# A change to a kernel

A Trainium2 kernel in raw Bass. Each change is traced through the code before it is run; then its result is given, and at the end why.

## The inputs

The reference program's inputs, by name, type and shape:

~~~text
L0_attn_x: float32 [16, 256, 128]
L0_attn_wq: float32 [128, 128]
L0_attn_bq: float32 [128]
L0_attn_wk: float32 [128, 128]
L0_attn_bk: float32 [128]
L0_attn_wv: float32 [128, 128]
L0_attn_bv: float32 [128]
L0_attn_wo: float32 [128, 128]
L0_attn_bo: float32 [128]
L0_attn_wi1: float32 [64, 128]
L0_attn_bi1: float32 [64]
L0_attn_wi2: float32 [1, 64]
L0_attn_bi2: float32 [1]
L0_ffn_wg: float32 [128, 8]
L0_ffn_w1: float32 [8, 128, 256]
L0_ffn_w3: float32 [8, 128, 256]
L0_ffn_w2: float32 [8, 256, 128]
L1_attn_w_qkv: float32 [128, 3072]
L1_attn_w_out: float32 [1024, 128]
L1_ffn_gate_w: float32 [8, 128]
L1_ffn_w_up: float32 [8, 256, 128]
L1_ffn_w_down: float32 [8, 128, 256]
L1_ffn_expert_bias: float32 [8]
L2_attn_Wq: float32 [128, 128]
L2_attn_Wk: float32 [128, 128]
L2_attn_Wv: float32 [128, 128]
L2_attn_Wqkv: float32 [384, 128]
L2_attn_bqkv: float32 [384]
L2_attn_Wop: float32 [32, 128]
L2_attn_W2: float32 [1, 32]
L2_attn_b2: float32 [1]
L2_ffn_w1_w: float32 [512, 128]
L2_ffn_w1_s: float32 [512]
L2_ffn_w2_w: float32 [512, 128]
L2_ffn_w2_s: float32 [512]
L2_ffn_h1_w: float32 [512, 512]
L2_ffn_h1_s: float32 [512]
L2_ffn_h2_w: float32 [512, 512]
L2_ffn_h2_s: float32 [512]
L2_ffn_w3_w: float32 [128, 512]
L2_ffn_w3_s: float32 [128]
L3_attn_Wq: float32 [128, 1024]
L3_attn_Wk: float32 [128, 1024]
L3_attn_Wv: float32 [128, 1024]
L3_attn_Wo: float32 [1024, 128]
L3_attn_bo: float32 [128]
L3_ffn_kernel: float32 [128, 128]
L3_ffn_bias: float32 [128]
L3_ffn_a: float32 [128, 16]
L3_ffn_b: float32 [16, 128]
~~~

## The kernel

This version passes the check below. Parts that the changes do not touch are left out, as marked.

~~~python
import numpy as np
import concourse.bass as bass
from concourse import mybir
from contextlib import ExitStack
B, S, D = 16, 256, 128
TILES = B * S // 128
PASSES = B // 2
H0, HD0 = 16, 8
KEEP = int(S * 0.3)
E0, CAP, HID0 = 8, 512, 256
ROW = D + E0
HEADS, HD = 16, 64
E1, HID1 = 8, 256
# ... lines 14 to 36 left out
def width(pack):
    return sum(n for _, n in PACKS[pack])
# ... lines 39 to 48 left out
def program(nc, ins, out):
    F32, BF16, U32, I32 = mybir.dt.float32, mybir.dt.bfloat16, mybir.dt.uint32, mybir.dt.int32
    ALU, ACT, AX = mybir.AluOpType, mybir.ActivationFunctionType, mybir.AxisListType.X
    ctx = ExitStack()
    with ctx:
        address = {}
        def sb(name, cols, dt=F32):
            made = ctx.enter_context(nc.sbuf_tensor(name, [128, cols], dt))
            if dt == F32:
                address[name] = nc.sbuf_base - 4 * cols
            return made
        def rounded(name, array, start, *shape):
            n = int(np.prod(shape))
            v = nc.alloc_sbuf_tensor_at(name, [128, n], mybir.dt.float32r, offset=address[array] + 4 * start, align_bytes=4)[:, :]
            return v.rearrange("p (a b) -> p a b", b=shape[1]) if len(shape) == 2 else v
# ... lines 64 to 73 left out
        def sem(name):
            return ctx.enter_context(nc.semaphore(name))
        def views(region, pack):
            got, at = {}, 0
            for name, n in PACKS[pack]:
                got[name] = region[:, at:at + n]
                at += n
            return got
        x_t = sb("x_sb", (TILES + 4) * D)
        x_sb = x_t[:, :].rearrange("p (t d) -> p t d", d=D)
        regions = {p: sb("w_" + p, width(p)) for p in ("const", "l0", "f0", "l1", "l2")}
        regions["l3"] = regions["f0"]
        W = {p: views(regions[p], p) for p in ("const", "l0", "f0", "l1", "l2", "l3")}
        qk_t = sb("qk", 4 * HEADS * HD)
        qk_raw = {"qk1": qk_t[:, 0:2 * HEADS * HD], "qk3": qk_t[:, 2 * HEADS * HD:]}
        mask1, mask3 = sb("mask1", 384, BF16), sb("mask3", 384, BF16)
# ... lines 90 to 95 stand in the diff
        C = W["const"]
        ident = C["ident"]
        top = [0]
        def carve(*shape):
            n = int(np.prod(shape))
            v = work[:, top[0]:top[0] + n]
            top[0] += n
            assert top[0] <= 19000, top[0]
            if len(shape) == 2:
                v = v.rearrange("p (a b) -> p a b", b=shape[1])
            if len(shape) == 3:
                v = v.rearrange("p (a b c) -> p a b c", b=shape[1], c=shape[2])
            return v
# ... lines 109 to 112 left out
        w_in, w_all = {}, {}
        for packs in LOADS:
            for p in packs:
                w_in[p], w_all[p] = (sem("in_" + "_".join(packs)) if p == packs[0] else w_in[packs[0]]), 16 * len(packs)
        phase_end = sem("phase_end")
        weights_split, qk_rest, weights_rest = sem("weights_split"), sem("qk_rest"), sem("weights_rest")
# ... lines 119 to 125 stand in the diff
            eng.drain().then_inc(phase_end, 1)
            eng.wait_ge(phase_end, 4 * n)
        pe_prog, act_prog, dve_prog, pool_prog, sp_prog = [], [], [], [], []
        def arena(region, cols):
            at = [0]
            def take(*shape):
# ... lines 132 to 134 left out
                assert at[0] <= cols, (at[0], cols)
# ... lines 136 to 144 left out
        u32 = lambda ap: ap.bitcast(U32)
        CT = CAP // 128
        ROUNDS = 15
# ... lines 148 to 150 left out
        top[0] = 0
        xn_all = carve(TILES, D)
        scratch_b = top[0]
# ... lines 154 to 163 stand in the diff
        t_bits, cand, kept3, kept, cnt3 = carve(1), carve(3), carve(3), carve(1), carve(3)
        pos, hi = carve(256), carve(256)
        eq8 = carve(256 * CT).bitcast(BF16).rearrange("p (j a c) -> p j a c", a=2, c=CT)
        lo16 = carve(128).bitcast(BF16).rearrange("p (i b e) -> p i b e", b=B, e=E0)
# ... lines 168 to 174 stand in the diff
        in_l2 = arena(regions["l2"], width("l2"))
        PT0 = in_l2(H0, 256)
        vblk = [in_l2(4, 128) for _ in range(3)]
        qT = [in_l2(256) for _ in range(2)]
        in_qk = arena(qk_t, 4 * HEADS * HD)
        in_l1 = arena(regions["l1"], width("l1"))
# ... lines 181 to 183 left out
        st_all, mv_all = in_l1(TILES, 6), in_l1(TILES, 2)
# ... lines 185 to 200 left out
        x_part = [sem(f"x_in{c}") for c in range(4)]
        ident_in = sem("ident_in")
        g_set, d_set, g_stat, g_agg, g_var, g_pow = sem("g_set"), sem("d_set"), sem("g_stat"), sem("g_agg"), sem("g_var"), sem("g_pow")
        g_xn, g_tr, g_xT, g_lg, g_lgT, g_lgn, g_h, g_hd, g_im, g_row = (sem("g_" + n) for n in (
            "normed", "turned", "turned_out", "logits", "logits_out", "logits_turned", "hidden", "hidden_out", "importance", "importance_out"))
        g_sm, g_ex, g_sct, g_bv = sem("g_softmax"), sem("g_exps"), sem("g_scores_turned"), sem("g_bias")
        g_own, g_ownc, g_xnp, g_id = sem("g_own_turned"), sem("g_own_out"), sem("g_normed_pool"), sem("g_ident16")
        a_order = sem("a_order")
        a_sel, a_A, a_qe, a_xse, a_B, a_kse, a_kb, a_va, a_vbe = (sem("a_" + n) for n in (
            "kept", "queries_kept", "queries_out", "kept_out", "values_keys", "keys_out", "key_blocks", "values_out", "value_blocks"))
        a_s, a_sub, a_exp, a_pt, a_pte, a_o, a_nrm, a_out, a_x, a_bias = (sem("a_" + n) for n in (
            "scores", "shifted", "exps", "turned", "turned_out", "heads", "normed", "output", "added", "biased"))
# ... lines 213 to 218 stand in the diff
            xv = ins["x"].rearrange("b (i p) d -> p (b i) d", p=128)
            sp.dma_start(x_sb[:, 0:8, :], xv[:, 0:8, :]).then_inc(x_part[0], 16)
            sp.dma_start(regions["const"][:, 0:128], ins["const"][:, 0:128]).then_inc(ident_in, 16)
            sp.dma_start(x_sb[:, 8:16, :], xv[:, 8:16, :]).then_inc(x_part[1], 16)
            sp.dma_start(regions["l0"][:, :], ins["l0"]).then_inc(w_in["l0"], 16)
            for c in (2, 3):
                sp.dma_start(x_sb[:, 8 * c:8 * c + 8, :], xv[:, 8 * c:8 * c + 8, :]).then_inc(x_part[c], 16)
            sp.dma_start(regions["const"][:, 128:], ins["const"][:, 128:]).then_inc(w_in["const"], 16)
            sp.dma_start(regions["f0"][:, :], ins["f0"]).then_inc(w_in["f0"], 16)
        def sp_rows(sp):
            sp.wait_ge(g_xn, TILES // 4)
            sp.wait_ge(g_xnp, 4)
            sp.dma_start(rows_v[:, :, 0:D], xn_all[:, :, :]).then_inc(rows_out, 16)
            sp.wait_ge(g_sm, 8)
# ... lines 233 to 238 stand in the diff
            pool.memset(x_sb[:, TILES:, :], 0.0).then_inc(g_set, 1)
            pool.wait_ge(g_set, 3)
            for c in range(4):
# ... lines 242 to 244 left out
                for t in range(8 * c + 5, 8 * c + 8):
                    last = pool.tensor_scalar(xn_all[:, t, :], x_sb[:, t, :], mv_all[:, t, 0:1], rstd_all[:, t:t + 1], ALU.subtract, ALU.mult)
# ... lines 247 to 252 left out
            def value_blocks(c):
                pool.wait_ge(a_va, c + 1)
# ... lines 255 to 257 left out
            def biased(c):
                tt = slice(2 * c, 2 * c + 2)
                pool.tensor_tensor(x_sb[:, tt, :], x_sb[:, tt, :], spread(bo_eff.unsqueeze(1), 2, D), ALU.add).then_inc(a_bias, 1)
            pool.wait_ge(w_in["const"], 16)
# ... lines 262 to 264 left out
            pool.wait_ge(g_xn, TILES // 4)
            for t in range(B):
                if t + 1 < B:
# ... lines 268 to 271 left out
            pool.wait_ge(rows_out, 48)
            for e in range(E0):
                if e >= 3:
# ... lines 275 to 280 stand in the diff
                act.wait_ge(g_tr, h + 1)
                act.activation(xnT_all[:, 512 * h:512 * h + 512], PS[h % 2][:, :], ACT.Copy).then_inc(g_xT, 1)
            def hidden_out(k):
# ... lines 284 to 291 left out
            def logits_out(n):
                act.wait_ge(g_lg, n + 1)
                act.activation(lgT[n], PS[2 + n][:, :], ACT.Copy).then_inc(g_lgT, 1)
            act.wait_ge(ident_in, 16)
            act.activation(ident16[:, :], ident, ACT.Copy).then_inc(g_id, 1)
            act.wait_ge(w_in["l0"], 16)
# ... lines 298 to 315 left out
            def queries_kept_out(c):
                act.wait_ge(a_A, c + 1)
                need(act, a_B, c - 1)
                act.activation(xselT[c % 2], PS[7][:, 256:256 + KEEP], ACT.Copy).then_inc(a_xse, 1)
                need(act, a_s, 2 * (c - 1))
                act.activation(qT[c % 2], PS[7][:, 0:256], ACT.Identity, bias=L["bq"]).then_inc(a_qe, 1)
            def keys_out(c):
# ... lines 323 to 326 left out
                act.activation(vals[c % 2][0:KEEP], PS[7][0:KEEP, 0:128], ACT.Copy).then_inc(a_va, 1)
            def exps(c, q):
                w = P0[c % 2][q]
                act.wait_ge(a_sub, 2 * c + q + 1)
                act.activation(w, w, ACT.Exp, scale=float(1 / np.sqrt(HD0))).then_inc(a_exp, 1)
            def turned_out(c, groups):
                for j in groups:
                    act.wait_ge(a_pt, 8 * c + j + 1)
                    if j == 0:
                        need(act, a_o, c)
                    act.activation(PT0[0:KEEP, 2 * j:2 * j + 2, :].rearrange("p c t -> p (c t)"), PS[4 + j % 2][0:KEEP, :], ACT.Copy).then_inc(a_pte, 1)
# ... lines 338 to 341 left out
            for t in range(B):
                if t + 1 < B:
                    queries_kept_out(t + 1)
                if t:
                    turned_out(t - 1, range(0, 4))
                if t:
                    turned_out(t - 1, range(4, 8))
                if t + 1 < B:
# ... lines 350 to 356 stand in the diff
            def link(ins):
                k[0] += 1
                ins.then_inc(a_order, 1)
                dve.wait_ge(a_order, k[0])
            def normed(c):
                dve.wait_ge(g_pow, c + 1)
                for t in range(8 * c, 8 * c + 5):
                    last = dve.tensor_scalar(xn_all[:, t, :], x_sb[:, t, :], mv_all[:, t, 0:1], rstd_all[:, t:t + 1], ALU.subtract, ALU.mult)
# ... lines 365 to 379 left out
            def shifted(c, q):
# ... lines 381 to 383 left out
                dve.tensor_tensor(P0[c % 2][q].rearrange("p (g h) k -> p g h k", h=GROUP), SCORES,
                                  spread(mx0[q].rearrange("p (g h) -> p g h", h=GROUP).unsqueeze(3), 4, GROUP, KEEP), ALU.subtract).then_inc(a_sub, 1)
# ... lines 386 to 397 left out
            def decide(r):
                if r % 2:
                    dve.wait_ge(a_A, (r + 1) // 2 + 2)
                    dve.wait_ge(a_qe, (r + 1) // 2 + 2)
                else:
                    dve.wait_ge(a_B, r // 2 + 2)
                    dve.wait_ge(a_va, r // 2 + 2)
                link(dve.scalar_tensor_tensor(u32(kept3), PS[7][:, 500:503], CAP - 0.5, u32(C["bits"][:, 3 * r:3 * r + 3]), ALU.is_ge, ALU.mult))
                dve.sem_inc(a_dec, 1)
# ... lines 407 to 462 left out
            def heads_normed(c):
                dve.wait_ge(a_o, c + 1)
                need(dve, a_out, c - 1)
                link(dve.reciprocal(rs, PS[6][:, 256:512]))
                dve.tensor_tensor(oT0[c % 2], PS[6][:, 0:256], rs, ALU.mult).then_inc(a_nrm, 1)
            def added(c):
                tt = slice(2 * c, 2 * c + 2)
                dve.wait_ge(a_out, c + 1)
                dve.wait_ge(a_bias, c + 1)
                dve.tensor_tensor(x_sb[:, tt, :], x_sb[:, tt, :], PS[6][:, 256:512].rearrange("p (t d) -> p t d", d=D), ALU.add).then_inc(a_x, 1)
# ... lines 473 to 498 left out
            for n in range(2):
# ... lines 500 to 504 left out
                dve.tensor_tensor(halves(lg_all, n).rearrange("p (g c) e -> p c g e", c=4), logits, spread(mx.unsqueeze(3), 4, 4, E0),
                                  ALU.subtract).then_inc(g_sm, 1)
# ... lines 507 to 509 left out
            dve.tensor_reduce(sm_all, ex_all, AX, ALU.add).then_inc(g_sm, 1)
# ... lines 511 to 518 left out
            for t in range(B):
                shifted(t, 0)
                if t == 0:
                    dve.wait_ge(g_bv, 2)
                    dve.tensor_tensor(bo_eff, PS[6][:, 256:384], L["bo"], ALU.add).then_inc(g_bv, 1)
# ... lines 524 to 547 left out
                if 2 * t < ROUNDS:
                    decide(2 * t)
                if 2 * t + 1 < ROUNDS:
# ... lines 551 to 553 left out
                if OH_FROM <= t < OH_FROM + 4:
                    list_sum(2 * (t - OH_FROM))
                if t == LIST_STEP + 1:
# ... lines 557 to 566 stand in the diff
                pe.wait_ge(g_xn, h + 1)
                need(pe, g_xnp, (h + 1) // 2)
                need(pe, g_xT, h - 1)
                for n in range(4):
                    last = pe.transpose(PS[h % 2][:, n * 128:(n + 1) * 128], xn_all[:, 4 * h + n, :], ident)
                last.then_inc(g_tr, 1)
# ... lines 573 to 597 left out
            def logits_turned(n):
                pe.wait_ge(g_lgT, n + 1)
                pe.wait_ge(g_xT, TILES // 4)
# ... lines 601 to 667 left out
            def weights_turned(c, groups):
                pe.wait_ge(a_exp, 2 * c + 2)
                for j in groups:
                    need(pe, a_pte, 8 * c + j - 1)
                    if c == LIST_STEP + 1 and j == 0:
                        pe.wait_ge(b_pos, 2)
                    for h in range(2):
                        for q in range(2):
                            last = pe.transpose(PS[4 + j % 2][0:KEEP, h * 256 + q * 128:h * 256 + (q + 1) * 128], P0[c % 2][q][:, 2 * j + h, :], ident)
                    last.then_inc(a_pt, 1)
            def heads(c):
                pe.wait_ge(a_pte, 8 * c + 8)
                pe.wait_ge(a_vbe, c + 1)
                need(pe, a_x, c)
                for n, to in ((0, slice(0, 256)), (1, slice(256, 512))):
                    for j in range(4):
                        for g in range(4):
                            d = slice(32 * g, 32 * g + 32)
                            w = vblk[c % 3][0:KEEP, j, d] if n == 0 else C["vsel"][0:KEEP, j * 128 + 32 * g:j * 128 + 32 * g + 32]
                            last = pe.matmul(PS[6][d, to], w, PT0[0:KEEP, GROUP * g + j, :], start=(j == 0), stop=(j == 3), skip_group_check=True)
                last.then_inc(a_o, 1)
            def output(c):
                pe.wait_ge(a_nrm, c + 1)
                for n in range(2):
                    last = pe.matmul(PS[6][:, 256 + n * 128:256 + (n + 1) * 128], oT0[c % 2][:, n * 128:(n + 1) * 128], L["woT"], start=True, stop=True,
                                     skip_group_check=True)
                last.then_inc(a_out, 1)
            pe.wait_ge(ident_in, 16)
            pe.wait_ge(w_in["l0"], 16)
# ... lines 697 to 717 left out
            pe.wait_ge(w_in["const"], 16)
# ... lines 719 to 722 left out
            for t in range(B):
# ... lines 724 to 740 left out
                if t >= 2:
                    output(t - 2)
                if t:
                    weights_turned(t - 1, range(4, 8))
                if t + 1 < B:
                    values_keys(t + 1)
                if t == LIST_STEP + 1:
                    pe.wait_ge(b_list, 3)
                    pe.wait_ge(a_pte, 8 * t - 1)
                    for n in range(2):
                        last = pe.transpose(PS[4][:, n * 128:(n + 1) * 128], cum[:, n * 128:(n + 1) * 128], ident)
# ... lines 752 to 778 stand in the diff
                    dve.wait_ge(b_tr, e - 1)
                for t in range(CT):
# ... lines 781 to 795 stand in the diff
                    dve.wait_ge(b_up, u + 1)
# ... lines 797 to 833 stand in the diff
                    act.wait_ge(b_up, u + 1)
# ... lines 835 to 846 stand in the diff
                    pe.wait_ge(b_xe, e - 1)
# ... lines 848 to 853 stand in the diff
                    pe.wait_ge(b_y, e - 1)
                for t in range(CT):
                    for c in range(2):
# ... lines 857 to 883 stand in the diff
        def attention(name, layer, qk, mask, pack, phase, last_layer):
            L = W[pack]
            moe = not last_layer
            F = lambda n: f"{name}_{n}"
            wide = HEADS * HD
            top[0] = 0
            xnc, st, mv, ve, rstd = carve(2, D), carve(2, 6), carve(2, 2), carve(2), carve(2)
            xnT = [carve(256) for _ in range(2)]
            xn_at = top[0]
            carve(4, 256)
# ... lines 894 to 907 stand in the diff
            pt = [carve(384) for _ in range(4)]
            ot = [carve(HEADS // 2, 256) for _ in range(2)]
            nmx, sm, rc = carve(4, 2), carve(4, 2), carve(4, 2)
            if moe:
# ... lines 912 to 917 stand in the diff
            m_from = 0 if moe else 128
            Q0, Q1 = slice(256, 384), slice(0, 256)
            MISC = []
            for s in STEPS:
                MISC.append((s, "q", s))
                for n, at in ((1, 6), (2, 14)):
                    if s == at:
                        MISC.append((s, "t", n))
# ... lines 926 to 971 left out
            else:
                ln_b, pre_q = sig("biased", 2, 2), sem("pre_q")
            w_hi, w_lo, w_rest = 4 * (layer == 3), 2 * (layer == 3), 2 * (layer == 3)
            def pe_(pe):
# ... lines 976 to 978 left out
                def turn():
                    for t in range(2):
                        mm = pe.transpose(side[:, t * 128:(t + 1) * 128], xnc[:, t, :], ident)
                    return mm
# ... lines 983 to 997 left out
                def output(n):
                    for j in range(HEADS // 2):
                        for t in range(2):
                            mm = pe.matmul(side[:, t * 128:(t + 1) * 128], ot[n][:, j, t * 128:(t + 1) * 128],
                                           L["wout"][:, j * 128:(j + 1) * 128], start=(j == 0 and t == 0),
                                           stop=(moe and j == HEADS // 2 - 1), skip_group_check=True)
                    if last_layer:
                        for t in range(2):
                            mm = pe.matmul(side[:, t * 128:(t + 1) * 128], xnT[n][:, t * 128:(t + 1) * 128], w_eff,
                                           start=False, stop=True, skip_group_check=True)
                    return mm
# ... lines 1009 to 1034 left out
                def step(i, s, least):
# ... lines 1036 to 1075 left out
                    if moe and u >= least:
                        e, p = u % E1, u // E1 % 2
                        if u in (1, NP):
                            pe.wait_ge(weights_rest, w_rest + 2)
# ... lines 1080 to 1099 left out
                turn().then_inc(full_("t"), 1)
                pe.wait_ge(qk_rest, w_lo + 2)
                pe.wait_ge(weights_rest, w_rest + 1)
                for s in range(NP, NP + FIRST):
                    step(-1, s, NP)
                pe.wait_ge(*free(-1, "o", 1))
                pe.sem_inc(full_("o"), 1)
                for i in range(PASSES):
# ... lines 1108 to 1125 stand in the diff
                        for g in (2 * j, 2 * j + 1):
                            act.wait_ge(s_mx.s, s_mx.at(i, g))
                            act.wait_ge(s_t.s, s_t.at(i, g - 4))
# ... lines 1129 to 1132 left out
                    if j >= least:
                        act.wait_ge(s_pv.s, s_pv.at(i, 2 * j + 1))
                        act.wait_ge(*made(i, "o", j // 8 - 2))
                        act.activation(ot[j // 8 % 2][:, j % 8, :], PS[5][:, 0:256], ACT.Copy).then_inc(s_ot.s, 1)
# ... lines 1137 to 1141 left out
                    for at, kind, n in MISC:
# ... lines 1143 to 1145 left out
                        if kind == "q":
                            act.wait_ge(s_f.s, s_f.at(i, 2 * n - 3))
                            act.activation(qp[n % 2], PS[BANK["q"]][:, :], ACT.Copy).then_inc(empty_(kind), 1)
                        if kind == "t":
                            turned_out(n % 2)
                        if kind == "g":
                            act.wait_ge(g_w.s, g_w.at(i, n - 2))
                            act.activation(ex, side[:, 0:2 * E1].rearrange("p (t e) -> p t e", e=E1), ACT.Exp, scale=-1.0).then_inc(empty_(kind), 1)
# ... lines 1154 to 1158 left out
            def dve_(dve):
                k = [0]
                def mark(ins):
                    k[0] += 1
                    ins.then_inc(dv.s, 1)
# ... lines 1164 to 1177 left out
                def normed(tile):
                    for t in range(2):
                        ins = dve.tensor_scalar(xnc[:, t, :], x_sb[:, tile + t, :], mv[:, t, 0:1], rstd[:, t:t + 1], ALU.subtract, ALU.mult)
                    ins.then_inc(ln_x.s, 1)
                def rest(p):
                    dve.tensor_tensor(x_lo[p], xnT[p], x_hi[p].bitcast(F32), ALU.subtract).then_inc(x_s.s, 1)
                if last_layer:
                    dve.wait_ge(w_in[pack], w_all[pack])
# ... lines 1186 to 1191 left out
                    dve.tensor_scalar(w_eff, L["kernel"], scl[:, 1:2], 1.5 * 2 ** 23, ALU.mult, ALU.add).then_inc(pre_q, 1)
                    dve.wait_ge(pre_q, 5)
                    dve.tensor_scalar(w_eff, w_eff, 1.5 * 2 ** 23, -8.0, ALU.subtract, ALU.max).then_inc(pre_q, 1)
                    dve.wait_ge(pre_q, 6)
                    dve.tensor_scalar(w_eff, w_eff, 7.0, scl[:, 0:1], ALU.min, ALU.mult).then_inc(pre_q, 1)
                    dve.tensor_tensor(brow, L["bias"], L["bo"], ALU.add).then_inc(pre_q, 1)
                    dve.wait_ge(pre_q, 8)
# ... lines 1199 to 1209 stand in the diff
                    dve.tensor_tensor(w_eff, w_eff, PS[2][:, 0:128], ALU.add).then_inc(pre_q, 1)
                    dve.wait_ge(pre_q, 9)
                LN = ((0, 10, 4), (1, NP + 2, 6))
                def step(i, s, least):
# ... lines 1214 to 1244 left out
                    for at, kind, n in MISC:
# ... lines 1246 to 1255 left out
                        if kind == "g":
# ... lines 1257 to 1268 left out
                            dve.wait_ge(f_x.s, f_x.at(i, E1 * (n - 1) - 1))
# ... lines 1270 to 1272 left out
                    if moe and u >= least:
                        e, w = u % E1, wt2[u // E1 % 2]
                        dve.wait_ge(f_d.s, f_d.at(i, u))
                        dve.wait_ge(g_w.s, g_w.at(i, u // E1 - 2))
                        dve.wait_ge(f_x.s, f_x.at(i, u - 1))
                        for t in range(2):
                            row_ = x_sb[:, 4 * i + 2 * (u // E1) + t, :]
                            ins = dve.scalar_tensor_tensor(row_, PS[7][:, t * 128:(t + 1) * 128], w[:, t, e:e + 1], row_, ALU.mult, ALU.add)
                        ins.then_inc(f_x.s, 1)
                    for at, kind, n in MISC:
                        if at == s and kind == "o" and not least:
                            dve.wait_ge(*made(i, kind, n))
                            if moe:
                                dve.wait_ge(f_x.s, f_x.at(i, E1 * n + E1 - 1))
# ... lines 1287 to 1289 left out
                            dve.tensor_tensor(x_sb[:, tt, :], x_sb[:, tt, :], side.rearrange("p (t d) -> p t d", d=D),
                                              ALU.add).then_inc(empty_(kind), 1)
# ... lines 1292 to 1301 left out
            def pool_(pool):
                if last_layer:
# ... lines 1304 to 1308 left out
                def bias(tile):
                    tt = bass.ds(tile, 2)
# ... lines 1311 to 1321 stand in the diff
                def step(i, s, least):
                    j = s - 2
                    if j >= least:
                        for g in (2 * j, 2 * j + 1):
                            pool.wait_ge(s_rc.s, s_rc.at(i, g))
                            for q, cols in enumerate((Q0, Q1)):
                                w = pr[g % 4][:, cols]
                                ins = pool.tensor_tensor(w, w, spread(rc[:, g % 4, q:q + 1], w.shape[1]), ALU.mult)
                            ins.then_inc(s_nm.s, 1)
# ... lines 1331 to 1347 left out
            def sp_(sp):
                if layer == 1:
                    sp.wait_ge(phase_end, 4 * (phase - 1))
                    sp.dma_start(regions["l2"][:, :], ins["l2"]).then_inc(w_in["l2"], 16)
                    sp.dma_start(regions["l3"][:, 0:width("l3")], ins["l3"]).then_inc(w_in["l3"], 16)
            pe_prog.append(pe_)
            act_prog.append(act_)
# ... lines 1355 to 1361 stand in the diff
            xnc, st, mv, ve, rstd = carve(4, D), carve(4, 6), carve(4, 2), carve(4), carve(4)
            xnT, qin, rq, qT = carve(512), carve(512), carve(512), carve(512)
            kb = carve(G2, 512)
# ... lines 1365 to 1395 left out
            pre, pre_k = sem("l2_pre"), sem("l2_pre_k")
            def pe_(pe):
                pe.wait_ge(w_in["l2"], w_all["l2"])
                pe.matmul(PS[0][:, 0:1], L["wop"][0:32, :], L["w2c"][0:32, :], start=True, stop=True).then_inc(pre, 1)
                def turn():
                    for t in range(4):
                        mm = pe.transpose(PS[4][:, t * 128:(t + 1) * 128], xnc[:, t, :], ident)
                    mm.then_inc(m_f.s, 1)
# ... lines 1404 to 1407 left out
                with pe.Fori(0, PASSES) as i:
                    def free(n):
                        pe.wait_ge(m_e.s, m_e.at(i, place[n] - 1))
                    def up(c, which=range(2)):
                        if c == 0 and which[0] == 0:
                            pe.wait_ge(f_jg.s, f_jg.at(i, -1))
                        if c >= 2:
                            pe.wait_ge(dv.s, dv.at(i, c - 2))
                        for n in which:
                            mm = pe.matmul(PS[UP_BANKS[c % 2][n]][:, :], L[("w1", "w2")[n]][:, c * 128:(c + 1) * 128], xnT, start=True, stop=True)
                        if which[-1] == 1:
                            mm.then_inc(f_ab.s, 1)
# ... lines 1420 to 1590 left out
            def dve_(dve):
# ... lines 1592 to 1623 left out
                w3 = L["w3"].rearrange("p (c d) -> p c d", d=D)
# ... lines 1625 to 1629 left out
                with dve.Fori(0, PASSES) as i:
# ... lines 1631 to 1636 left out
                    def gated(c):
                        dve.wait_ge(f_s.s, f_s.at(i, c))
                        if c == 0:
                            dve.wait_ge(f_i.s, f_i.at(i, -1))
                        dve.scalar_tensor_tensor(h0[:, c, :], PS[UP_BANKS[c % 2][1]][:, :], L["s2"][:, c:c + 1], sa[c % 2], ALU.mult, ALU.mult).then_inc(dv.s, 1)
                        k[0] += 1
# ... lines 1643 to 1675 left out
                    def turned_out(*which):
                        for n in which:
                            dve.wait_ge(t_f.s, t_f.at(i, n))
                            dve.wait_ge(pv.s, pv.at(i, n - G2))
                            dve.tensor_copy(pt[n % G2], PS[(3, 4)[n % 2]][:, 0:384]).then_inc(t_e.s, 1)
# ... lines 1681 to 1697 left out
                    dve.tensor_tensor(x_sb[:, tt, :], x_sb[:, tt, :], PS[2][:, :].rearrange("p (t d) -> p t d", d=D), ALU.add).then_inc(o_e.s, 1)
                    assert k[0] == dv.n, (k[0], dv.n)
            def pool_(pool):
# ... lines 1701 to 1703 left out
                for n, w in enumerate(("h1", "h2")):
                    pool.wait_ge(pre, PRE - 2)
                    pool.tensor_tensor(lo_w[n], L[w], hi_w[n].bitcast(F32), ALU.subtract).then_inc(pre, 1)
# ... lines 1707 to 1714 left out
            pe_prog.append(pe_)
            act_prog.append(act_)
            dve_prog.append(dve_)
# ... lines 1718 to 1724 stand in the diff
            sp.wait_ge(stored, 16)
        block = ctx.enter_context(nc.Block())
        def run(eng, prog):
# ... lines 1728 to 1731 left out
        def _(sp):
            for phase in sp_prog:
# ... lines 1734 to 1747 left out
def lay_out(a):
# ... lines 1749 to 1763 left out
    be = np.arange(128)
# ... lines 1765 to 1781 left out
    f0 = {k: a["L0_ffn_" + k].transpose(1, 0, 2).reshape(128, -1) for k in ("w1", "w3")}
    f0["w2"] = chunks(a["L0_ffn_w2"].reshape(-1, D))
    l1 = {"wv": a["L1_attn_w_qkv"][:, 2048:], "wout": chunks(a["L1_attn_w_out"]),
# ... lines 1785 to 1794 left out
    qk1 = {"wq": a["L1_attn_w_qkv"][:, :1024], "wk": a["L1_attn_w_qkv"][:, 1024:2048]}
    qk3 = {"wq": a["L3_attn_Wq"], "wk": a["L3_attn_Wk"]}
# ... lines 1797 to 1803 left out
    l3 = {"wv": a["L3_attn_Wv"], "wout": chunks(a["L3_attn_Wo"]), "kernel": a["L3_ffn_kernel"], "bias": rows(a["L3_ffn_bias"]),
# ... lines 1805 to 1811 left out
def kernel(**inputs):
# ... lines 1813 to 1816 left out
    ins = {n: nc.dram_tensor(f"in_{n}", v.shape, mybir.dt.float32, kind="ExternalInput").ap() for n, v in arrays.items()}
# ... lines 1818 to 1821 left out
~~~

## The check

Each version is built for the chip and then run in the instruction-level simulator with its race detector on. The run must end, and the outputs must be finite and agree with the reference within bounds. A version can fail by a data race, a semaphore race, a deadlock, NaN or inf, wrong values, a read of memory that it has not written, or a refusal by the build. The simulator fills memory that was never written with NaN and refuses most reads of bytes that still belong to an earlier tile.

## Change 1, to the kernel above

~~~diff
--- before.py
+++ after.py
@@ -90,6 +90,7 @@
         ident16 = sb("ident16", 128, BF16)
         half, one = sb("minus_half", 32), sb("one", 1)
         fresh = sb("fresh", E1 * HID1)
+        values1 = sb("values1", HEADS * HD)
         work = sb("work", 19000)
         PS_all = ctx.enter_context(nc.psum_tensor("bank", [128, 8 * 512], F32))
         PS = [PS_all[:, 512 * j:512 * (j + 1)] for j in range(8)]
@@ -119,7 +120,8 @@
         stored = sem("stored")
         rows_d = nc.dram_tensor("normed_rows", (B * S, ROW), F32, kind="Internal").ap()
         res_d = nc.dram_tensor("residual", (B * S, D), F32, kind="Internal").ap()
-        rows_v, res_v = (d.rearrange("(t p) c -> p t c", p=128) for d in (rows_d, res_d))
+        acc_d = nc.dram_tensor("even_experts", (B * S, D), F32, kind="Internal").ap()
+        rows_v, res_v, acc_v = (d.rearrange("(t p) c -> p t c", p=128) for d in (rows_d, res_d, acc_d))
         rows_out = sem("rows_out")
         out_v = out.rearrange("b (i p) d -> p (b i) d", p=128)
         def close(eng, n):
@@ -154,10 +156,13 @@
         rows_at = top[0]
         rows_all = carve(TILES * D)
         carve(E0 * CT * ROW - TILES * D)
-        xg = work[:, rows_at:rows_at + E0 * CT * ROW].rearrange("p (t c) -> p t c", c=ROW)
+        xg_cols = work[:, rows_at:rows_at + E0 * CT * ROW]
+        xg = xg_cols.rearrange("p (t c) -> p t c", c=ROW)
+        SPLIT1_AT = 19000 - 2 * HEADS * HD
         xnT_at = top[0]
         xnT_all = carve(TILES * D)
         scT = carve(2, 128)
+        idx = carve(E0 * CT).bitcast(U32)
         scT_f = scT.rearrange("p i t -> p (i t)")
         ones256, eq, gt, cum = carve(256), carve(256), carve(256), carve(256)
         eqn, allow, offs, ngt, total, first = (carve(1) for _ in range(6))
@@ -168,7 +173,6 @@
         lists16 = carve(256 * CT * 2).bitcast(BF16).rearrange("p (j a k w) -> p j a k w", a=2, k=CT, w=2)
         lists_rhs = lists16.rearrange("p (i b e) a k w -> p i b e a (k w)", b=B, e=E0)
         iota16, zero16 = carve(64).bitcast(BF16), carve(64).bitcast(BF16)
-        idx = carve(E0 * CT).bitcast(U32)
         bo_eff = carve(128)
         oh_t = fresh[:, :]
         oh = [fresh[:, n * E0 * 32:(n + 1) * E0 * 32].bitcast(BF16).rearrange("p (e s) -> p e s", s=64) for n in range(OH_BUFS)]
@@ -213,6 +217,7 @@
         a_find, a_dec = sem("a_find"), sem("a_decided")
         b_list, b_oh, b_ohu, b_idx, b_pos = sem("b_list"), sem("b_onehot"), sem("b_onehot_used"), sem("b_idx"), sem("b_pos")
         b_got = [sem(f"b_got{e}") for e in range(3)]
+        b_zero = sem("b_zero")
         def sp_load(sp):
             for s in sigs:
                 sp.sem_inc(s.s, s.n)
@@ -233,6 +238,10 @@
             for n in range(2):
                 sp.dma_start(rows_v.rearrange("p (b i) c -> p i b c", i=2)[:, n, :, D:ROW], sc_nat[:, n, :, :]).then_inc(rows_out, 16)
             sp.wait_ge(rows_out, 48)
+            sp.wait_ge(g_set, 3)
+            for k in range(TILES // 4):
+                sp.dma_start(acc_v[:, 4 * k:4 * k + 4, :], x_sb[:, TILES:, :]).then_inc(b_zero, 16)
+            sp.wait_ge(b_zero, 16 * TILES // 4)
         def pool_layer0(pool):
             pool.memset(half[:, :], -0.5).then_inc(g_set, 1)
             pool.memset(one[:, :], 1.0).then_inc(g_set, 1)
@@ -275,6 +284,7 @@
                     pool.wait_ge(b_got[e % 3], 16 * CT * (e // 3))
                 for t in range(CT):
                     pool.indirect_dma_start(xg[:, CT * e + t, :], None, rows_d, slot(e, t)).then_inc(b_got[e % 3], 16)
+            experts_pool(pool)
         def act_layer0(act):
             L = W["l0"]
             def rows_turned_out(h):
@@ -350,7 +360,7 @@
                     keys_out(t + 1)
                 exps(t, 0)
                 exps(t, 1)
-            turned_out(B - 1, range(8))
+            experts_act(act, turned_out)
         def dve_layer0(dve):
             L = W["l0"]
             k = [0]
@@ -557,10 +567,7 @@
                     list_rows()
                 if OH_FROM <= t < OH_FROM + 4:
                     onehots(2 * (t - OH_FROM) + 1)
-            heads_normed(B - 2)
-            added(B - 2)
-            heads_normed(B - 1)
-            added(B - 1)
+            experts_dve(dve, heads_normed, added)
         def pe_layer0(pe):
             L = W["l0"]
             def turn(h):
@@ -752,27 +759,28 @@
                     last.then_inc(b_pos, 1)
                 if t:
                     heads(t - 1)
-            output(B - 2)
-            weights_turned(B - 1, range(8))
-            heads(B - 1)
-            output(B - 1)
+            experts_pe(pe, weights_turned, heads, output)
         slot = lambda e, t: bass.IndirectOffsetOnAxis(ap=idx[:, CT * e + t:CT * e + t + 1], axis=0)
-        sp_prog.append(sp_load)
-        sp_prog.append(sp_rows)
-        pe_prog.append(pe_layer0)
-        act_prog.append(act_layer0)
-        dve_prog.append(dve_layer0)
-        pool_prog.append(pool_layer0)
         in_xn, in_xnT = arena(work[:, 0:scratch_b], scratch_b), arena(work[:, xnT_at:xnT_at + TILES * D], TILES * D)
         xs = [in_xn(CT, D) for _ in range(2)]
         xeT = [in_xn(512) for _ in range(2)]
         sa = [in_xn(512) for _ in range(2)]
         y = [in_xn(CT, D) for _ in range(2)]
         hh = [in_xnT(2, 512) for _ in range(2)]
-        b_acc, b_added, x_back = sem("b_acc"), sem("b_added"), sem("x_back")
+        acc_back = xg_cols[:, 0:TILES * D]
+        b_acc, acc_in, x_sum = sem("b_acc"), sem("even_experts_in"), sem("x_sum")
+        x_back = [sem(f"x_back{c}") for c in range(4)]
+        b_added = [sem("b_added_even"), sem("b_added_odd")]
         b_xs, b_tr, b_xe, b_up, b_sa, b_g, b_dn, b_y = (sem("b_" + n) for n in ("scaled", "turned", "turned_out", "up", "silu", "gated", "down", "y"))
         masks_raw = regions["l2"][:, 0:width("masks")]
-        def dve_ffn0(dve):
+        WIDE = HEADS * HD
+        raw1 = views(qk_raw["qk1"], "qk1")
+        qk_hi1, wv_hi1 = rounded("l1_qk_hi", "work", SPLIT1_AT, 2, WIDE), rounded("l1_wv_hi", "values1", 0, WIDE)
+        qk_lo1, wv_lo1 = rounded("l1_qk_lo", "qk", 0, 2, WIDE), rounded("l1_wv_lo", "w_l1", 0, WIDE)
+        up_hi1, up_lo1 = rounded("l1_up_hi", "fresh", 0, E1 * HID1), rounded("l1_up_lo", "w_l1", 2 * WIDE, E1 * HID1)
+        split1 = qk_hi1, wv_hi1, qk_lo1, wv_lo1, up_hi1, up_lo1
+        L1 = W["l1"]
+        def experts_dve(dve, heads_normed, added):
             def scaled(e):
                 dve.wait_ge(b_got[e % 3], 16 * CT * (e // 3 + 1))
                 if e >= 2:
@@ -781,15 +789,7 @@
                     r = xg[:, CT * e + t, :]
                     last = dve.tensor_scalar(xs[e % 2][:, t, :], r[:, 0:D], r[:, D + e:D + e + 1], None, ALU.mult)
                 last.then_inc(b_xs, 1)
-            def out_(e):
-                dve.wait_ge(b_dn, e + 1)
-                if e >= 2:
-                    dve.wait_ge(b_added, 16 * CT * (e - 1))
-                dve.tensor_copy(y[e % 2].rearrange("p t d -> p (t d)"), PS[6 + e % 2][:, :]).then_inc(b_y, 1)
-            scaled(0)
-            for e in range(E0):
-                if e + 1 < E0:
-                    scaled(e + 1)
+            def gated(e):
                 for c in range(2):
                     u = 2 * e + c
                     dve.wait_ge(b_sa, u + 1)
@@ -797,37 +797,79 @@
                     if e >= 2:
                         dve.wait_ge(b_dn, e - 1)
                     dve.tensor_tensor(hh[e % 2][:, c, :], sa[c], PS[4 + c][:, :], ALU.mult).then_inc(b_g, 1)
-                if e >= 1:
-                    out_(e - 1)
+            def out_(e):
+                dve.wait_ge(b_dn, e + 1)
+                if e >= 2:
+                    dve.wait_ge(b_added[e % 2], 16 * CT * (e // 2))
+                dve.tensor_copy(y[e % 2].rearrange("p t d -> p (t d)"), PS[6 + e % 2][:, :]).then_inc(b_y, 1)
+            dve.wait_ge(a_A, B)
+            heads_normed(B - 2)
+            scaled(0)
+            added(B - 2)
+            scaled(1)
+            heads_normed(B - 1)
+            gated(0)
+            added(B - 1)
+            for e in range(1, E0):
+                if e + 1 < E0:
+                    scaled(e + 1)
+                gated(e)
+                out_(e - 1)
+                if e == 5:
+                    dve.wait_ge(weights_split, 1)
+                    dve.scalar_tensor_tensor(qk_lo1[:, 0, :], raw1["wq"], HD ** -0.5, qk_hi1[:, 0, :].bitcast(F32), ALU.mult, ALU.subtract).then_inc(qk_rest, 1)
+                if e == 6:
+                    dve.wait_ge(weights_split, 2)
+                    dve.tensor_tensor(qk_lo1[:, 1, :], raw1["wk"], qk_hi1[:, 1, :].bitcast(F32), ALU.subtract).then_inc(qk_rest, 1)
+                    dve.wait_ge(weights_split, 3)
+                    dve.tensor_tensor(wv_lo1, L1["wv"], wv_hi1.bitcast(F32), ALU.subtract).then_inc(weights_rest, 1)
             out_(E0 - 1)
-            dve.wait_ge(x_back, 64)
-        def pool_ffn0(pool):
-            pool.wait_ge(b_acc, 16)
+            dve.wait_ge(weights_split, 4)
+            dve.tensor_tensor(up_lo1, L1["up"], up_hi1.bitcast(F32), ALU.subtract).then_inc(weights_rest, 1)
+            dve.wait_ge(acc_in, 16)
+            for c in (0, 1, 2):
+                dve.wait_ge(x_back[c], 16)
+                dve.tensor_tensor(x_sb[:, 8 * c:8 * c + 8, :], x_sb[:, 8 * c:8 * c + 8, :],
+                                  acc_back[:, 1024 * c:1024 * c + 1024].rearrange("p (t d) -> p t d", d=D), ALU.add).then_inc(x_sum, 1)
+            dve.wait_ge(x_sum, 3)
+        def experts_pool(pool):
+            pool.wait_ge(b_zero, 16 * TILES // 4)
             for e in range(E0):
+                if e == 1:
+                    pool.wait_ge(b_acc, 16)
                 pool.wait_ge(b_y, e + 1)
-                if e:
-                    pool.wait_ge(b_added, 16 * CT * e)
+                if e >= 2:
+                    pool.wait_ge(b_added[e % 2], 16 * CT * (e // 2))
                 for t in range(CT):
-                    pool.indirect_dma_start(res_d, slot(e, t), y[e % 2][:, t, :], None, compute_op=ALU.add).then_inc(b_added, 16)
+                    pool.indirect_dma_start(res_d if e % 2 else acc_d, slot(e, t), y[e % 2][:, t, :], None, compute_op=ALU.add).then_inc(b_added[e % 2], 16)
+            pool.wait_ge(acc_in, 16)
+            pool.wait_ge(x_back[3], 16)
+            pool.tensor_tensor(x_sb[:, 24:32, :], x_sb[:, 24:32, :], acc_back[:, 3072:4096].rearrange("p (t d) -> p t d", d=D), ALU.add)
         def sp_ffn0(sp):
-            sp.wait_ge(phase_end, 4)
+            sp.wait_ge(a_x, B)
             sp.dma_start(res_v, x_sb[:, 0:TILES, :]).then_inc(b_acc, 16)
+            sp.dma_start(qk_raw["qk1"], ins["qk1"]).then_inc(w_in["qk1"], 16)
             sp.dma_start(regions["l1"][:, :], ins["l1"]).then_inc(w_in["l1"], 16)
             sp.dma_start(masks_raw, ins["masks"]).then_inc(w_in["masks"], 16)
-            for qk in ("qk1", "qk3"):
-                sp.dma_start(qk_raw[qk], ins[qk]).then_inc(w_in[qk], 16)
-            sp.wait_ge(b_added, 16 * CT * E0)
+            sp.dma_start(qk_raw["qk3"], ins["qk3"]).then_inc(w_in["qk3"], 16)
+            sp.wait_ge(b_xs, E0)
+            sp.wait_ge(b_added[0], 16 * CT * E0 // 2)
+            sp.dma_start(acc_back.rearrange("p (t d) -> p t d", d=D), acc_v).then_inc(acc_in, 16)
+            sp.wait_ge(b_added[1], 16 * CT * E0 // 2)
+            sp.wait_ge(b_acc, 16)
             for c in range(4):
-                sp.dma_start(x_sb[:, 8 * c:8 * c + 8, :], res_v[:, 8 * c:8 * c + 8, :]).then_inc(x_back, 16)
-        def act_ffn0(act):
+                sp.dma_start(x_sb[:, 8 * c:8 * c + 8, :], res_v[:, 8 * c:8 * c + 8, :]).then_inc(x_back[c], 16)
+        def experts_act(act, turned_out):
             def evac(e):
                 act.wait_ge(b_tr, e + 1)
                 if e >= 2:
                     act.wait_ge(b_up, 2 * e - 2)
                 act.activation(xeT[e % 2], PS[e % 2][:, :], ACT.Copy).then_inc(b_xe, 1)
             evac(0)
+            turned_out(B - 1, range(8))
+            evac(1)
             for e in range(E0):
-                if e + 1 < E0:
+                if 0 < e and e + 1 < E0:
                     evac(e + 1)
                 for c in range(2):
                     u = 2 * e + c
@@ -835,12 +877,20 @@
                     if u >= 2:
                         act.wait_ge(b_g, u - 1)
                     act.activation(sa[c], PS[2 + c][:, :], ACT.Silu).then_inc(b_sa, 1)
+                if e == 4:
+                    act.wait_ge(w_in["qk1"], w_all["qk1"])
+                    act.activation(qk_hi1[:, 0, :], raw1["wq"], ACT.Copy, scale=HD ** -0.5).then_inc(weights_split, 1)
+                if e == 5:
+                    act.activation(qk_hi1[:, 1, :], raw1["wk"], ACT.Copy).then_inc(weights_split, 1)
+                if e == 6:
+                    act.wait_ge(w_in["l1"], w_all["l1"])
+                    act.activation(wv_hi1, L1["wv"], ACT.Copy).then_inc(weights_split, 1)
+            act.activation(up_hi1, L1["up"], ACT.Copy).then_inc(weights_split, 1)
             act.wait_ge(w_in["masks"], w_all["masks"])
             for mask, m in ((mask1, "m1"), (mask3, "m3")):
                 act.activation(mask[:, :], views(masks_raw, "masks")[m], ACT.Copy)
-        def pe_ffn0(pe):
+        def experts_pe(pe, weights_turned, heads, output):
             F = W["f0"]
-            pe.wait_ge(w_in["f0"], w_all["f0"])
             def turn(e):
                 pe.wait_ge(b_xs, e + 1)
                 if e >= 2:
@@ -848,6 +898,16 @@
                 for t in range(CT):
                     last = pe.transpose(PS[e % 2][:, t * 128:(t + 1) * 128], xs[e % 2][:, t, :], ident)
                 last.then_inc(b_tr, 1)
+            def up(e):
+                pe.wait_ge(b_xe, e + 1)
+                for c in range(2):
+                    u = 2 * e + c
+                    if u >= 2:
+                        pe.wait_ge(b_sa, u - 1)
+                        pe.wait_ge(b_g, u - 1)
+                    at = e * HID0 + c * 128
+                    pe.matmul(PS[2 + c][:, :], F["w1"][:, at:at + 128], xeT[e % 2], start=True, stop=True)
+                    pe.matmul(PS[4 + c][:, :], F["w3"][:, at:at + 128], xeT[e % 2], start=True, stop=True).then_inc(b_up, 1)
             def down(e):
                 pe.wait_ge(b_g, 2 * e + 2)
                 if e >= 2:
@@ -857,27 +917,32 @@
                         last = pe.matmul(PS[6 + e % 2][:, t * 128:(t + 1) * 128], hh[e % 2][:, c, t * 128:(t + 1) * 128],
                                          F["w2"][:, (2 * e + c) * D:(2 * e + c + 1) * D], start=(c == 0), stop=(c == 1))
                 last.then_inc(b_dn, 1)
+            output(B - 2)
+            pe.wait_ge(a_sub, 2 * B)
             turn(0)
-            for e in range(E0):
+            weights_turned(B - 1, range(8))
+            heads(B - 1)
+            turn(1)
+            pe.wait_ge(w_in["f0"], w_all["f0"])
+            up(0)
+            output(B - 1)
+            pe.wait_ge(a_va, B)
+            pe.wait_ge(a_dec, ROUNDS + 10)
+            for e in range(1, E0):
                 if e + 1 < E0:
                     turn(e + 1)
-                pe.wait_ge(b_xe, e + 1)
-                for c in range(2):
-                    u = 2 * e + c
-                    if u >= 2:
-                        pe.wait_ge(b_sa, u - 1)
-                        pe.wait_ge(b_g, u - 1)
-                    at = e * HID0 + c * 128
-                    pe.matmul(PS[2 + c][:, :], F["w1"][:, at:at + 128], xeT[e % 2], start=True, stop=True)
-                    pe.matmul(PS[4 + c][:, :], F["w3"][:, at:at + 128], xeT[e % 2], start=True, stop=True).then_inc(b_up, 1)
-                if e >= 1:
-                    down(e - 1)
+                up(e)
+                if e == 1:
+                    pe.wait_ge(a_x, B)
+                down(e - 1)
             down(E0 - 1)
-        pe_prog.append(pe_ffn0)
-        act_prog.append(act_ffn0)
-        dve_prog.append(dve_ffn0)
-        pool_prog.append(pool_ffn0)
+        sp_prog.append(sp_load)
+        sp_prog.append(sp_rows)
         sp_prog.append(sp_ffn0)
+        pe_prog.append(pe_layer0)
+        act_prog.append(act_layer0)
+        dve_prog.append(dve_layer0)
+        pool_prog.append(pool_layer0)
         NH, NP = 2 * HEADS, HEADS
         FIRST = 5
         STEPS = range(FIRST, NP + FIRST)
@@ -894,14 +959,11 @@
             x_hi, x_lo = ([rounded(F(f"{part}_{p}"), "work", xn_at + (2 * n + p) * 256, 256) for p in range(2)]
                           for n, part in enumerate(("xn_hi", "xn_lo")))
             raw = views(qk_raw[qk], qk)
-            home = "w_l1" if moe else "w_f0"
-            spare = ("w_f0", width("l3")) if moe else ("w_l1", 0)
-            qk_hi = rounded(F("qk_hi"), spare[0], spare[1], 2, wide)
-            wv_hi = rounded(F("wv_hi"), spare[0], spare[1] + 2 * wide, wide)
-            qk_lo = rounded(F("qk_lo"), "qk", 0 if moe else 2 * wide, 2, wide)
-            wv_lo = rounded(F("wv_lo"), home, 0, wide)
             if moe:
-                up_hi, up_lo = rounded(F("up_hi"), "fresh", 0, E1 * HID1), rounded(F("up_lo"), home, 2 * wide, E1 * HID1)
+                qk_hi, wv_hi, qk_lo, wv_lo, up_hi, up_lo = split1
+            else:
+                qk_hi, wv_hi = rounded(F("qk_hi"), "w_l1", 0, 2, wide), rounded(F("wv_hi"), "w_l1", 2 * wide, wide)
+                qk_lo, wv_lo = rounded(F("qk_lo"), "qk", 2 * wide, 2, wide), rounded(F("wv_lo"), "w_f0", 0, wide)
             v_sb = [carve(2, wide) for _ in range(2)]
             qp = [carve(512) for _ in range(2)]
             pr = [carve(384) for _ in range(4)]
@@ -912,6 +974,7 @@
                 h1, h2 = [carve(512) for _ in range(2)], [carve(512) for _ in range(2)]
                 ex, sg, bi, wt2 = carve(2, E1), carve(2, E1), carve(2, E1), [carve(2, E1) for _ in range(2)]
                 cgt, ceq, rk = carve(2, E1 * E1), carve(2, E1 * E1), carve(2, E1)
+                assert top[0] <= SPLIT1_AT
             else:
                 w_eff, brow = carve(128), carve(128)
                 qmax, scl = carve(2), carve(4)
@@ -1108,18 +1171,17 @@
                     for s in STEPS:
                         step(i, s, 0)
             def act_(act):
-                act.wait_ge(w_in[qk], w_all[qk])
-                act.activation(qk_hi[:, 0, :], raw["wq"], ACT.Copy, scale=HD ** -0.5).then_inc(weights_split, 1)
-                act.activation(qk_hi[:, 1, :], raw["wk"], ACT.Copy).then_inc(weights_split, 1)
-                act.wait_ge(w_in[pack], w_all[pack])
-                act.activation(wv_hi, L["wv"], ACT.Copy).then_inc(weights_split, 1)
+                if last_layer:
+                    act.wait_ge(w_in[qk], w_all[qk])
+                    act.activation(qk_hi[:, 0, :], raw["wq"], ACT.Copy, scale=HD ** -0.5).then_inc(weights_split, 1)
+                    act.activation(qk_hi[:, 1, :], raw["wk"], ACT.Copy).then_inc(weights_split, 1)
+                    act.wait_ge(w_in[pack], w_all[pack])
+                    act.activation(wv_hi, L["wv"], ACT.Copy).then_inc(weights_split, 1)
                 def turned_out(p):
                     act.activation(xnT[p], side, ACT.Copy)
                     act.activation(x_hi[p], side, ACT.Copy).then_inc(empty_("t"), 1)
                 act.wait_ge(*turned0)
                 turned_out(0)
-                if moe:
-                    act.activation(up_hi, L["up"], ACT.Copy).then_inc(weights_split, 1)
                 def step(i, s, least):
                     j = s - 2
                     if j >= least:
@@ -1199,11 +1261,13 @@
                 stats(None, 0)
                 moments()
                 variance(None)
-                dve.wait_ge(weights_split, w_hi + 2)
-                dve.scalar_tensor_tensor(qk_lo[:, 0, :], raw["wq"], HD ** -0.5, qk_hi[:, 0, :].bitcast(F32), ALU.mult, ALU.subtract).then_inc(qk_rest, 1)
+                if last_layer:
+                    dve.wait_ge(weights_split, w_hi + 2)
+                    dve.scalar_tensor_tensor(qk_lo[:, 0, :], raw["wq"], HD ** -0.5, qk_hi[:, 0, :].bitcast(F32), ALU.mult, ALU.subtract).then_inc(qk_rest, 1)
                 dve.wait_ge(ln_p.s, ln_p.before(0))
                 normed(0)
-                dve.tensor_tensor(qk_lo[:, 1, :], raw["wk"], qk_hi[:, 1, :].bitcast(F32), ALU.subtract).then_inc(qk_rest, 1)
+                if last_layer:
+                    dve.tensor_tensor(qk_lo[:, 1, :], raw["wk"], qk_hi[:, 1, :].bitcast(F32), ALU.subtract).then_inc(qk_rest, 1)
                 dve.wait_ge(*taken0)
                 rest(0)
                 if last_layer:
@@ -1311,11 +1375,9 @@
                     return pool.tensor_tensor(x_sb[:, tt, :], x_sb[:, tt, :], spread(brow.unsqueeze(1), 2, D), ALU.add)
                 pool.wait_ge(ln_v.s, ln_v.before(0))
                 power().then_inc(ln_p.s, 1)
-                pool.wait_ge(weights_split, w_hi + 3)
-                pool.tensor_tensor(wv_lo, L["wv"], wv_hi.bitcast(F32), ALU.subtract).then_inc(weights_rest, 1)
-                if moe:
-                    pool.wait_ge(weights_split, w_hi + 4)
-                    pool.tensor_tensor(up_lo, L["up"], up_hi.bitcast(F32), ALU.subtract).then_inc(weights_rest, 1)
+                if last_layer:
+                    pool.wait_ge(weights_split, w_hi + 3)
+                    pool.tensor_tensor(wv_lo, L["wv"], wv_hi.bitcast(F32), ALU.subtract).then_inc(weights_rest, 1)
                 if last_layer:
                     pool.wait_ge(ln_x.s, ln_x.before(0))
                     bias(0).then_inc(ln_b.s, 1)
@@ -1355,7 +1417,7 @@
             dve_prog.append(dve_)
             pool_prog.append(pool_)
             sp_prog.append(sp_)
-        attention("l1", 1, "qk1", mask1, "l1", 3, False)
+        attention("l1", 1, "qk1", mask1, "l1", 2, False)
         def layer2():
             L = W["l2"]
             top[0] = 0
@@ -1718,7 +1780,7 @@
             pool_prog.append(pool_)
         h0_late = regions["l1"][:, 0:C2 * 512].rearrange("p (c t) -> p c t", t=512)
         layer2()
-        attention("l3", 3, "qk3", mask3, "l3", 5, True)
+        attention("l3", 3, "qk3", mask3, "l3", 4, True)
         def sp_store(sp):
             sp.wait_ge(phase_end, 4 * (len(pe_prog)))
             sp.dma_start(out_v, x_sb[:, 0:TILES, :]).then_inc(stored, 16)
~~~

### Trace

1. The diff, hunk by hunk.
- `values1`: 1024 new fp32 columns.
- `acc_d`/`acc_v`: a second DRAM accumulator.
- `xg_cols`, `SPLIT1_AT = 19000 - 2048 = 16952`; `idx` moves to just after `scT`.
- `b_zero`: eight SP DMAs zero `acc_d` from `x_sb[:, TILES:, :]`.
- Expert code moves into the layer 0 functions as `experts_*`. Banks are 0/1 for turn, 2 to 5 for up, 6/7 for down.
- `b_added` and `x_back` become lists; `acc_in` and `x_sum` are new.
- The l1 weight split moves into the experts and writes `work`, `values1`, `fresh`, `qk`, `w_l1`.
- One phase goes: l1 is phase 2, l3 is phase 4.

2. Layout of `work`. `rows_at` 4096, `xg` 4096..8448, `xnT_all` to 12544, `scT` to 12800, `idx` to 12832, four 256s to 13856, 6 and 11 more to 13873, `pos`/`hi` to 14385, `eq8` to 15409, `lo16` to 15537, `lists16` to 17585, `iota16`/`zero16` to 17713, `bo_eff` to 17841. So of these `qk_hi1` (16952..19000) covers part of `lists16`, `iota16`, `zero16` and `bo_eff`, but no longer `idx`, which the scatters read to the end.

Can ACT at e == 4 overwrite a live one? By then ACT has waited `b_g` of at least 8. DVE's `gated` comes after `added(B - 1)`, which waited `a_bias` 16, so `bo_eff` is finished. The lists made `idx`, which precedes the gathers, `b_got` and `scaled`. Closed by those waits.

3. Attention's carve in l1: 276, `xnT` 788, 1812 after the rounding area, `v_sb` 5908, `qp` 6932, `pr` 8468, `pt` 10004, `ot` 14100, 24 more 14124, `h1`/`h2` 16172, `ex`/`sg`/`bi`/`wt2` 16252, `cgt`/`ceq`/`rk` 16524. `assert top[0] <= SPLIT1_AT` holds. The SBUF total cannot be formed, because most of `PACKS` is left out; 4 KiB per partition is added. The whole semaphore count is likewise unseen; seven are added.

4. Zeroing. Pool's three memsets each raise `g_set`; SP waits for 3. Eight DMAs of four tiles cover 32 tiles, and `16 * TILES // 4` is 128, the full sum, so no partial completion satisfies it. Pool waits 128 before the first scatter into `acc_d`.

5. Scatters. Do two accumulates onto the same rows overlap? e=0 goes to `acc_d`; e=1 waits `b_acc` and goes to `res_d`; e=2 waits `b_added[0] >= 64`; e=3 waits `b_added[1] >= 64`; e=7 waits `b_added[1] >= 192`. The Trainium skill states that an accumulate reads its destination and writes it later, so the earlier one must be waited for. Each parity has its own tensor and semaphore and waits for everything earlier in it. Within an expert the four DMAs carry different list slots; the list code is left out and unchanged. `out_(e)` reuses `y[e % 2]` after 64*(e//2) on the same parity, exactly the count through e-2.

6. Return path. SP waits `b_xs` 8 (last read of `xg`), `b_added[0]` 256, then loads `acc_back` over `xg`; `b_added[1]` 256 and `b_acc` 16 precede `x_back`. DVE adds chunks 0 to 2 after `acc_in` and its own `x_back[c]`; Pool adds chunk 3 likewise. The final Pool add has no increment, but `close` drains before `phase_end`. Every old byte has a wait behind it.

7. Overlap of `in_xn`/`in_xnT` with live attention data. `xs`, `xeT`, `sa`, `y` fill 0..4096, over `xn_all`. DVE waits `a_A` 16 before anything, which covers PE's reads; the rows DMA is covered by `rows_out` 48, then the gather, then `b_got`. `xeT` follows `b_tr`, and `hh` follows `gated`, both later on that chain.

8. Deadlock walk of the tail. PE `output(14)` needs `a_nrm` 15: DVE does `heads_normed(14)` first. PE waits `a_sub` 32 (in DVE's loop), and `turn(0)` needs `b_xs` 1: `scaled(0)` follows. DVE `added(14)` needs `a_out` 15, already issued. ACT `evac(0)` runs, then `turned_out(15)` against PE `weights_turned(15)`. `heads(15)` needs `a_pte` 128 and `a_x` 15. `turn(1)` needs `scaled(1)`, which follows `added(14)`. `up(0)` needs `b_xe` 1. ACT `evac(1)` needs `b_tr` 2, then Silu on `b_up`.

DVE `heads_normed(15)` needs `a_o` 16, and its `a_nrm` 16 frees `output(15)` without waiting for `gated(0)`. `added(15)` then raises `a_x` 16. In e=1, `turn(2)` needs `scaled(2)`, whose `b_tr` 1 is met; `up(1)` needs `b_sa` 1 and `b_g` 1 for c = 0, then `b_sa` 2 and `b_g` 2 for c = 1; `down(0)` needs `b_g` 2. No cycle. `a_dec >= ROUNDS + 10` rests on increments in omitted lines: 15 come from `decide`, the other 10 are unseen.

9. PSUM. Banks 0 to 3 are written after `a_sub` 32. Are banks 4/5 still being read by ACT when `up(0)` writes? `heads(15)` waited `a_pte` 128, which closes it. Bank 6: `down(0)` waits `a_x` 16. Bank 7: `a_va` 16 and `a_dec` 25 stand before `down(1)`.

10. SP loads after `a_x` 16: `qk` and `l2` (`PT0` under the masks) are dead, since `heads(15)` and `output(15)` precede. `l1` holds early statistics and scratch; its left-out users are not all printed.

11. Weight split. ACT raises 1, 2, 3, 4; DVE waits 1, 2, 3, 4 in the same order before writing the low parts in place over the raws. `qk_rest` ends at 2, `weights_rest` at 2, so l3's offsets 4, 2, 2 hold. DVE at e=5 waits for ACT after e=4, and at e=6 for ACT after e=6, whose Silu needs, besides `b_up`, only earlier `b_g`. `up_hi1` lands in `fresh` after all one-hots. ACT waited `w_in["l1"]` before the phase end, which covers l1's other readers. `values1` is written by ACT before DVE reads it.

12. Phases. Four programs remain; l1's SP part waits `4 * (2 - 1)` = 4, after the masks are read and `f0` is finished. l3's high parts use `w_l1` 0..3072 as before.

13. No fault found. The riskiest access is ACT's write of `qk_hi1` over `bo_eff` and the lists, closed by `b_g` behind `dve.wait_ge(a_bias, c + 1)`. Remaining doubt lies in SBUF space, the `a_dec` count and omitted arena users. The forecast is a pass.

Verdict before the run: it passes the check (chance of passing: 77 in 100).

### Result

The version passed the check. It also gave the right result on a Trainium2 chip.

## Why change 1 passed

A near version failed with a semaphore race:

~~~text
SemaphoreRace: DVE (I-20989) waits for semaphore $173 x_back >= 16, which can be met by SP (I-168) (incremented it to 16) and also by SP (I-171) (incremented it to 64): on hardware the wait may pass after either.
~~~

From that version to this one:

~~~diff
--- before.py
+++ after.py
@@ -769,5 +769,6 @@
         hh = [in_xnT(2, 512) for _ in range(2)]
         acc_back = xg_cols[:, 0:TILES * D]
-        b_acc, x_back, acc_in, x_sum = sem("b_acc"), sem("x_back"), sem("even_experts_in"), sem("x_sum")
+        b_acc, acc_in, x_sum = sem("b_acc"), sem("even_experts_in"), sem("x_sum")
+        x_back = [sem(f"x_back{c}") for c in range(4)]
         b_added = [sem("b_added_even"), sem("b_added_odd")]
         b_xs, b_tr, b_xe, b_up, b_sa, b_g, b_dn, b_y = (sem("b_" + n) for n in ("scaled", "turned", "turned_out", "up", "silu", "gated", "down", "y"))
@@ -828,5 +829,5 @@
             dve.wait_ge(acc_in, 16)
             for c in (0, 1, 2):
-                dve.wait_ge(x_back, 16 * (c + 1))
+                dve.wait_ge(x_back[c], 16)
                 dve.tensor_tensor(x_sb[:, 8 * c:8 * c + 8, :], x_sb[:, 8 * c:8 * c + 8, :],
                                   acc_back[:, 1024 * c:1024 * c + 1024].rearrange("p (t d) -> p t d", d=D), ALU.add).then_inc(x_sum, 1)
@@ -843,5 +844,5 @@
                     pool.indirect_dma_start(res_d if e % 2 else acc_d, slot(e, t), y[e % 2][:, t, :], None, compute_op=ALU.add).then_inc(b_added[e % 2], 16)
             pool.wait_ge(acc_in, 16)
-            pool.wait_ge(x_back, 64)
+            pool.wait_ge(x_back[3], 16)
             pool.tensor_tensor(x_sb[:, 24:32, :], x_sb[:, 24:32, :], acc_back[:, 3072:4096].rearrange("p (t d) -> p t d", d=D), ALU.add)
         def sp_ffn0(sp):
@@ -858,5 +859,5 @@
             sp.wait_ge(b_acc, 16)
             for c in range(4):
-                sp.dma_start(x_sb[:, 8 * c:8 * c + 8, :], res_v[:, 8 * c:8 * c + 8, :]).then_inc(x_back, 16)
+                sp.dma_start(x_sb[:, 8 * c:8 * c + 8, :], res_v[:, 8 * c:8 * c + 8, :]).then_inc(x_back[c], 16)
         def experts_act(act, turned_out):
             def evac(e):
~~~

The place where this could most easily break is the return of the residual. SP issues four DMAs back to back, each filling eight tiles of `x_sb`, and DVE starts adding the first chunk while later ones are still in flight. The line that keeps it right is `x_back = [sem(f"x_back{c}") for c in range(4)]`: each chunk has its own semaphore, so `dve.wait_ge(x_back[c], 16)` can be met only by that chunk's full sixteen increments.

The near version put all four on one `x_back`, with `dve.wait_ge(x_back, 16 * (c + 1))`. Its message names the wait for 16 and two SP DMAs that can meet it, I-168, which "incremented it to 16", and I-171, which "incremented it to 64".

The deciding rule is a skill page's: a DMA's engines finish independently, so with two DMAs in flight on one semaphore, a later DMA's early completions can fill the count before the earlier has landed. The message states the same ambiguity. Pool's old wait for 64 needed every increment, so the certain weakness lay in DVE's partial counts.

The scatters follow the same discipline: `b_added[e % 2]` is waited at the full count of everything issued on that parity before the next expert of that parity is issued.

The trace in hindsight. The forecast was right. Step 6 decided it, reading "`acc_in` and its own `x_back[c]`", though it did not say that a shared count would race.

Step 2 is false in one detail: "DVE's `gated` comes after `added(B - 1)`". In `experts_dve`, `gated(0)` stands before `added(B - 1)`; only `gated(1)` and later follow it. The conclusion holds, because a `b_g` of 8 needs `gated(3)`.

Step 7's "DVE waits `a_A` 16 before anything" is loose: it holds within `experts_dve`, which runs after the loop `for t in range(B)`. There the wait does stand before `scaled(0)`, the first write to `xs`, which is what the step needs.

The pass settles, for the check, the doubts about SBUF space and the `a_dec` count; the chip run agrees. Steps 2, 3, 5, 8, 10 and 11 lean on left-out lines: the list code, `PACKS`, ten `a_dec` increments, users of `l1` and `fresh`.

To carry over. When a change lets an engine consume chunks while several DMAs are in flight, check that each partial wait has a semaphore of its own, or that every increment it does not count is ordered after the wait or after the increments it counts; otherwise, on a shared one, only the full total of all increments issued proves that data landed.
